# A change to a kernel

A Trainium2 kernel in raw Bass. Each change is traced through the code before it is run; then its result is given, and at the end why.

## The inputs

From the reference program:

~~~python
kernel_name = 'mk_adaln_ffn_d2_seqx_r4_2b4a86'
~~~

The reference program's inputs, by name, type and shape:

~~~text
x: float32 [2, 1024, 256]
fside_16xSxS_0: float32 [16, 1024, 1024]
cond_64: float32 [2, 64]
mask_BxS_bk0: bool [2, 1024]
L0_cond_g_in: float32 [256]
L0_cond_null_attn_bias: float32 [16]
L0_cond_Wq: float32 [256, 1024]
L0_cond_Wkv: float32 [256, 128]
L0_cond_Wo: float32 [1024, 256]
L0_cond_g_out: float32 [256]
L0_ffn_norm_weight: float32 [256]
L0_ffn_router_weight: float32 [16, 256]
L0_ffn_router_bias: float32 [16]
L0_ffn_fc1_weight: float32 [16, 1024, 256]
L0_ffn_fc1_bias: float32 [16, 1024]
L0_ffn_fc2_weight: float32 [16, 256, 1024]
L0_ffn_fc2_bias: float32 [16, 256]
L1_cond_wt: float32 [8, 256]
L1_cond_wg: float32 [8, 64]
L1_cond_w_gate: float32 [8, 256, 128]
L1_cond_w_up: float32 [8, 256, 128]
L1_cond_w_down: float32 [8, 128, 256]
L1_cond_sw_gate: float32 [256, 256]
L1_cond_sw_up: float32 [256, 256]
L1_cond_sw_down: float32 [256, 256]
L1_ffn_w_router: float32 [256, 8]
L1_ffn_w1: float32 [8, 256, 1024]
L1_ffn_b1: float32 [8, 1024]
L1_ffn_w2: float32 [8, 1024, 256]
L1_ffn_b2: float32 [8, 256]
~~~

## The kernel

This version passes the check below. Parts that the changes do not touch are left out, as marked.

~~~python
from contextlib import ExitStack
import concourse.bass as bass
from concourse import mybir
P = 128
F32 = mybir.dt.float32
I32 = mybir.dt.int32
U32 = mybir.dt.uint32
U8 = mybir.dt.uint8
F32R = mybir.dt.float32r
HIGH = -4096
ALU = mybir.AluOpType
ACT = mybir.ActivationFunctionType
AX = mybir.AxisListType.X
ds = bass.ds
B, N, D = 2, 1024, 256
KD = D // P
T = B * N // P
QT = N // P
H, DH = 16, 64
# ... lines 20 to 22 left out
E1, M1 = 8, 128
# ... lines 24 to 38 left out
def bcast(ap, n):
    return ap.unsqueeze(2).to_broadcast([ap.shape[0], ap.shape[1], n])
def repeat(ap, n):
    return ap.unsqueeze(1).to_broadcast([ap.shape[0], n, ap.shape[1]])
def done(n):
    return n + 1
def moe_kernel(nc, x, bias, cond, condT, mask, g_in, null_bias, wq, wkv, wo, g_out, norm_w, rw, rb,
               w1, b1, w2, b2, wt, wg, wgate, wup, wdown, wr, v1, c1, v2, c2, out, upto="end"):
    with ExitStack() as ctx:
        def sem(name):
            return ctx.enter_context(nc.semaphore(name))
        def sb(name, shape, dt=F32, into=ctx):
            return into.enter_context(nc.sbuf_tensor(name, shape, dt))
        def ps(name, shape, into):
            return into.enter_context(nc.psum_tensor(name, shape, F32))
# ... lines 54 to 59 left out
        x_sb = sb("x_sb", [P, T, D])
        ident = sb("ident", [P, P])
# ... lines 62 to 93 left out
        lg_all = sb("lg", [P, T + 1, E0], into=mid)
        LT_all = sb("LT", [E0, B * N + P], into=mid)
        lg, LT = lg_all[:, 0:T], LT_all[:, 0:B * N]
# ... lines 97 to 194 left out
        with ExitStack() as ph:
# ... lines 196 to 223 left out
            pt, pk, pv, pn = [pS[:, n] for n in range(4)]
# ... lines 225 to 252 left out
                def link(ins):
                    steps[0] += 1
                    ins.then_inc(moments, 1)
                    dve.wait_ge(moments, steps[0])
# ... lines 257 to 278 left out
            def keys_values_act(act):
# ... lines 280 to 285 left out
                for half in range(2):
                    rows = slice(half * DH, (half + 1) * DH)
# ... lines 288 to 322 left out
            with nc.Block() as block:
# ... lines 324 to 360 left out
                def _(pe):
# ... lines 362 to 366 left out
                    def route(n):
# ... lines 368 to 441 left out
                def _(act):
                    keys_values_act(act)
                    last = act.alloc_register("act_last")
# ... lines 445 to 451 left out
                    def rows_out(n, to, rows):
                        act.wait_ge(f_step, n * FSTEP + FSTEP)
                        act.dma_start(to, rows).then_inc(row_out, 16)
                    def dead_rows_out(n):
                        with act.If(n < 1):
                            act.wait_ge(f_step, FSTEP)
                            act.dma_start(table[0:B * N, 0:D].rearrange("(t p) d -> p t d", p=P),
                                          repeat(row[:], T)).then_inc(dead_rows, 16)
                    def dead_logits(n):
                        with act.If(n < 1):
                            act.wait_ge(lt_kept, 1)
                            act.activation(lg[:], repeat(lg_all[:, T], T), ACT.Copy).then_inc(dead_kept, 1)
                            act.wait_ge(q_done, done(1))
                            act.activation(LT[:].rearrange("e (t p) -> e t p", p=P), repeat(LT_all[:, B * N:], T),
                                           ACT.Copy).then_inc(dead_kept, 1)
                    def queries(b, qt, nq):
                        root(nq, 9)
                        act.wait_ge(q_proj, nq + 1)
                        for g in range(2):
                            act.activation(qT[:, 4 * g:4 * g + 4].rearrange("p c q -> p (c q)"), pT[:, g], ACT.Copy,
                                           scale=DH ** -0.5).then_inc(q_ready, 1)
                        root(nq, 22)
                        dead_rows_out(nq)
                    def keys(b, qt, kt, nq, nk):
# ... lines 476 to 480 left out
                        def keep(g):
                            act.wait_ge(t_done, nk * 4 + g + 1)
                            if g >= 2:
                                act.wait_ge(pv_done, done(nk * 4 + g - 1))
                            act.activation(PT[:, g % 2].rearrange("p h q -> p (h q)"), pT[:, g % 2], ACT.Copy).then_inc(pt_ready, 1)
# ... lines 486 to 491 left out
                    def after(b, qt, nq, nk):
                        columns(nq)
                        act.wait_ge(ot_done, nq * 2 + 4)
                        act.activation(OT[:, FC // 2:FC].rearrange("p c q -> p (c q)"), pT[:, 1], ACT.Copy).then_inc(ot_high, 1)
# ... lines 496 to 509 left out
                def _(dve):
                    keys_values_dve(dve)
                    def moments_of(at, rows):
                        dve.bn_stats(st6[:], rows).then_inc(f_step, 1)
                        dve.wait_ge(f_step, at + 1)
                        dve.tensor_tensor(mv[:, 1:2], st6[:, 1:2], st6[:, 4:5], ALU.add).then_inc(f_step, 1)
                        dve.tensor_tensor(mv[:, 2:3], st6[:, 1:2], st6[:, 4:5], ALU.subtract).then_inc(f_step, 1)
                        dve.tensor_tensor(mv[:, 4:5], st6[:, 2:3], st6[:, 5:6], ALU.add).then_inc(f_step, 1)
                        dve.wait_ge(f_step, at + 4)
                        dve.tensor_scalar(mv[:, 0:1], mv[:, 1:2], 0.5, None, ALU.mult).then_inc(f_step, 1)
                        dve.tensor_tensor(mv[:, 3:4], mv[:, 2:3], mv[:, 2:3], ALU.mult).then_inc(f_step, 1)
                        dve.tensor_scalar(mv[:, 5:6], mv[:, 4:5], 1.0 / D, EPS, ALU.mult, ALU.add).then_inc(f_step, 1)
                        dve.wait_ge(f_step, at + 7)
                    last = dve.alloc_register("dve_last")
                    dve.reg_mov(last, T)
                    def turned(n):
                        dve.wait_ge(ot_done, 2 * n + 1)
                        dve.tensor_copy(OT[:, 0:FC // 2].rearrange("p c q -> p (c q)"), pT[:, 0]).then_inc(ot_ready, 1)
                    def norms(n, heads_done):
                        at = n * FSTEP
                        dve.wait_ge(o_proj, heads_done)
                        dve.tensor_copy(yr[:], pO[:, 0, 0:D]).then_inc(f_step, 1)
                        dve.wait_ge(f_step, at + 1)
                        moments_of(at + 1, yr[:])
                        dve.scalar_tensor_tensor(mv[:, 5:6], mv[:, 3:4], 0.25, mv[:, 5:6], ALU.mult, ALU.add).then_inc(f_step, 1)
                        dve.wait_ge(f_root, n * 2 + 1)
                        dve.reciprocal(mv[:, 7:8], mv[:, 6:7]).then_inc(f_step, 1)
                        dve.wait_ge(f_step, at + 10)
                        dve.tensor_scalar(yr[:], yr[:], mv[:, 0:1], mv[:, 7:8], ALU.subtract, ALU.mult).then_inc(f_step, 1)
                        dve.wait_ge(f_step, at + 11)
                        dve.tensor_tensor(yr[:], yr[:], go_b[:], ALU.mult).then_inc(f_step, 1)
                        dve.wait_ge(f_step, at + 12)
                        moments_of(at + 12, yr[:])
                        dve.tensor_tensor(mv[:, 4:5], mv[:, 0:1], mv[:, 0:1], ALU.mult).then_inc(f_step, 1)
                        dve.scalar_tensor_tensor(mv[:, 5:6], mv[:, 3:4], 0.25, mv[:, 5:6], ALU.mult, ALU.add).then_inc(f_step, 1)
                        dve.wait_ge(f_step, at + 21)
                        dve.tensor_tensor(mv[:, 5:6], mv[:, 5:6], mv[:, 4:5], ALU.add).then_inc(f_step, 1)
                        dve.wait_ge(f_root, n * 2 + 2)
                        dve.reciprocal(mv[:, 7:8], mv[:, 6:7]).then_inc(f_step, 1)
                        dve.wait_ge(f_step, at + 23)
                        dve.wait_ge(row_out, done(n * 16))
                        dve.scalar_tensor_tensor(row[:], yr[:], mv[:, 7:8], nw_b[:], ALU.mult, ALU.mult).then_inc(f_step, 1)
                    def router(n):
                        dve.wait_ge(lg_done, n + 1)
                        dve.tensor_tensor(lgr[:], pS[:, 1, 0:E0], rb_b[:], ALU.add).then_inc(lg_row, 1)
                    def keep(n):
                        tile = dve.snap(last)
                        dve.wait_ge(lg_row, n + 1)
                        dve.tensor_scalar(lg_all[:, ds(tile, 1)].rearrange("p a e -> p (a e)"), lgr[:], 1.0, None,
                                          ALU.mult).then_inc(lt_kept, 1)
                        dve.wait_ge(lt_done, n + 1)
                        dve.tensor_scalar(LT_all[:, ds(tile * P, P)], pS[0:E0, 2, 0:P], 1.0, None,
                                          ALU.mult).then_inc(q_done, 1)
# ... lines 563 to 621 left out
                    def after(b, qt, nq, nk):
# ... lines 623 to 626 left out
                        dve.tensor_tensor(O[:], O[:], bcast(st[:, RL], DH), ALU.mult).then_inc(o_ready, 1)
# ... lines 628 to 641 left out
        with ExitStack() as picked:
            b1_sb = sb("b1_sb", [P, E0, FC], into=picked)
            b2_sb = sb("b2_sb", [P, E0, D], into=picked)
            with ExitStack() as ph:
# ... lines 646 to 669 left out
                soft, soft_exp, gates_out, step, e_in, chunk_in, lists_in, pe_step, c_step = [
                    sem(n) for n in ("soft", "soft_exp", "gates_out", "pick_step", "e_in", "chunk_in", "lists_in",
# ... lines 672 to 674 left out
                with nc.Block() as block:
                    @block.sync
                    def _(sp):
# ... lines 678 to 681 left out
                        sp.dma_start(table[0:B * N, D:ROW].rearrange("(t p) e -> p t e", p=P), lg[:]).then_inc(gates_out, 16)
# ... lines 683 to 708 left out
                    def _(dve):
                        dve.tensor_reduce(top[:, 0], lg[:], AX, ALU.max).then_inc(soft, 1)
                        dve.wait_ge(soft, 1)
                        dve.tensor_tensor(lg[:], lg[:], bcast(top[:, 0], E0), ALU.subtract).then_inc(soft, 1)
                        dve.wait_ge(soft_exp, 1)
                        dve.tensor_reduce(top[:, 0], lg[:], AX, ALU.add).then_inc(soft, 1)
# ... lines 715 to 717 left out
                        dve.tensor_tensor(lg[:], lg[:], bcast(top[:, 1], E0), ALU.mult).then_inc(soft, 1)
# ... lines 719 to 722 left out
                        def link(ins):
                            put(ins)
                            dve.wait_ge(step, steps[0])
# ... lines 726 to 787 left out
                    def _(act):
                        act.wait_ge(soft, 2)
                        act.activation(lg[:], lg[:], ACT.Exp).then_inc(soft_exp, 1)
                    @block.tensor
                    def _(pe):
# ... lines 793 to 804 left out
                        pe.transpose(pv[:, 2 * P:3 * P], place[:, 1], ident[:]).then_inc(pe_step, 1)
# ... lines 806 to 818 left out
            def expert_phase(tag, src, width, dst, out_width, gidx, sidx, gates, from_row, b1t, b2t, w1t, w2t,
                             experts, act_fn, counts):
                with ExitStack() as ph:
# ... lines 822 to 831 left out
                    (gathered, turned, xt_ready, fc1_done, gelu_done, fc2_done, y_read, yg_ready, scattered, gi_set,
                     si_set, spare_set) = [sem(f"{tag}_{n}") for n in names]
# ... lines 834 to 854 left out
                    with nc.Block() as block:
# ... lines 856 to 868 left out
                        def _(pool):
                            def gather(j, n):
                                pool.tensor_copy(gi[:], gidx[:, ds(j, 1)] if not isinstance(j, int) else gidx[:, j:j + 1]).then_inc(gi_set, 1)
# ... lines 872 to 877 left out
                            pool.wait_ge(turned, 1)
# ... lines 879 to 881 left out
                            def body(j, e, u):
                                pool.wait_ge(turned, j + 2)
# ... lines 884 to 897 left out
                        def _(pe):
                            def turn(j):
# ... lines 900 to 902 left out
                                ins.then_inc(turned, 1)
# ... lines 904 to 922 left out
                        def _(act):
                            def body(j, e, u):
                                act.wait_ge(fc2_done, done(j))
                                for c in range(FC):
                                    if c % 4 == 0:
                                        act.wait_ge(fc1_done, j * 2 + c // 4 + 1)
                                    act.activation(hT[:, c], pH[:, c // 4, (c % 4) * P:(c % 4 + 1) * P], act_fn,
                                                   bias=b1t[:, ds(e, 1), c]).then_inc(gelu_done, 1)
                            per_block(act, "act", body)
                        @block.vector
                        def _(dve):
                            def column(j):
                                dve.wait_ge(turned, j + 1)
# ... lines 936 to 943 left out
                            def body(j, e, u):
# ... lines 945 to 951 left out
                                gate = gates[:, ds(j, 1)]
# ... lines 953 to 958 left out
            expert_phase("m", table[0:B * N, :], ROW, acc0, D + 1, idx, idx, gtab, True, b1_sb, b2_sb, w1, w2,
# ... lines 960 to 965 left out
        lg = sb("lg2", [P, T, E1], into=late)
        oh = sb("oh", [P, 2, T, E1], into=late)
        best2 = sb("best2", [P, 2, T], into=late)
        red = sb("red", [P, 2, T], into=late)
        scr = sb("scr", [P, T, E1], into=late)
        rev = sb("rev", [P, E1], into=late)
        c1_sb = sb("c1_sb", [P, E1, FC], into=late)
        c2_sb = sb("c2_sb", [P, E1, KD], into=late)
        dense = ctx.enter_context(ExitStack())
        xc = sb("xc", [P, T, D], into=dense)
# ... lines 976 to 982 stand in the diff
            link_exp()
            link(dve.tensor_reduce(red[:, 0], lg[:], AX, ALU.add))
            link(dve.reciprocal(red[:, 1], red[:, 0]))
            link(dve.tensor_tensor(lg[:], lg[:], bcast(red[:, 1], E1), ALU.mult))
        def top_two(dve, link):
            for n in range(2):
                link(dve.tensor_reduce(best2[:, n], lg[:], AX, ALU.max))
                link(dve.tensor_tensor(scr[:], lg[:], bcast(best2[:, n], E1), ALU.is_equal))
                link(dve.tensor_tensor(scr[:], scr[:], repeat(rev[:], T), ALU.mult))
                link(dve.tensor_reduce(red[:, 0], scr[:], AX, ALU.max))
# ... lines 993 to 999 stand in the diff
        TC = CH // P
        GW = 2 * KD * M1 + D
        cw = sb("cw", [P, 2, GW], into=dense)
        cw_in = [sem(f"cw_in{u}") for u in range(2)]
        def load_gated(eng, e, u):
            one = ds(e, 1)
            eng.dma_start(cw[:, u, 0:KD * M1].rearrange("p (k m) -> p k m", k=KD),
                          wgate[one].rearrange("a (k p) m -> p (a k) m", p=P)).then_inc(cw_in[u], 16)
            eng.dma_start(cw[:, u, KD * M1:2 * KD * M1].rearrange("p (k m) -> p k m", k=KD),
# ... lines 1009 to 1086 stand in the diff
            f_in, f_step, cond_done, cond_kept, f_exp = [
                sem(f"f_{n}") for n in ("in", "step", "cond_done", "cond_kept", "exp")]
            cparts = sb("cparts", [P, 2, 2, GW], F32R, into=ph)
            spent = sums[:].rearrange("p t d -> p (t d)")
            half = TC * (D + 1)
            hid = spent[:, 0:2 * CH].rearrange("p (u n) -> p u n", u=2)
            ga = spent[:, half:half + CH]
# ... lines 1094 to 1100 stand in the diff
                                        "hid_ready", "hi_ready", "lo_ready", "down_done", "acc_done")]
            def all_steps(eng, body):
                def pair(r, peeled):
                    for u in range(2):
                        for c in range(NCH):
                            body(2 * r + u, (2 * r + u) * NCH + c, u, c, peeled and u == 1)
                pair(0, False)
                with eng.Fori(1, EG // 2 - 1) as r:
                    pair(r, False)
                pair(EG // 2 - 1, True)
            def gated_sync(sp):
                for u in range(RING):
                    load_expert(sp, v1, v2, u, u)
                with sp.Fori(0, EG // 2 - 1) as r:
                    for u in range(2):
                        sp.wait_ge(w_split, 2 * r + u + 1)
                        load_gated(sp, 2 * r + u + 2, u)
                sp.wait_ge(result_set, 16)
            def rest_of_weights(pool, e, u):
                pool.wait_ge(w_kept, e + 1)
                pool.tensor_tensor(cparts[:, u, 1], cw[:, u], cparts[:, u, 0], ALU.subtract).then_inc(w_split, 1)
            def gated_pool(pool):
                def body(e, s, u, c, last):
                    if c == 1 and not last:
# ... lines 1125 to 1127 left out
                    pool.tensor_tensor(hidl[:, c % 2], hid[:, c % 2], hidh[:, c % 2], ALU.subtract).then_inc(lo_ready, 1)
                rest_of_weights(pool, 0, 0)
                all_steps(pool, body)
            def gated_tensor(pe):
                def up(u, c):
                    chunk = slice(c * CH, (c + 1) * CH)
                    for n, pp in enumerate((pG, pU)):
                        for k in range(KD):
                            at = slice((n * KD + k) * M1, (n * KD + k + 1) * M1)
                            for wn, xn in ((0, 1), (1, 0), (0, 0)):
# ... lines 1138 to 1157 stand in the diff
                        for hn, wn in ((hidl, 0), (hidh, 1), (hidh, 0)):
                            ins = pe.matmul(pY[:, c % 2, j // 2, (j % 2) * D:(j % 2 + 1) * D], hn[:, c % 2, j * P:(j + 1) * P],
                                            cparts[:, u, wn, 2 * KD * M1:GW], start=(hn is hidl), stop=(hn is hidh and wn == 0))
                    ins.then_inc(down_done, 1)
                all_steps(pe, body)
            def gated_scalar(act):
                def keep(u, e, arrived):
                    act.wait_ge(cw_in[u], arrived)
                    act.activation(cparts[:, u, 0], cw[:, u], ACT.Copy).then_inc(w_kept, 1)
                def body(e, s, u, c, last):
# ... lines 1168 to 1184 stand in the diff
                    dve.wait_ge(lk_ready, s + 1)
                    if not isinstance(s, int) or s >= 2:
# ... lines 1187 to 1193 stand in the diff
                    dve.wait_ge(down_done, s + 3)
                    dve.wait_ge(acc_done, done(s + 1))
                    for j in range(4):
                        t = 4 * c + j
                        ins = dve.scalar_tensor_tensor(xc[:, t], pY[:, c % 2, j // 2, (j % 2) * D:(j % 2 + 1) * D],
                                                       W[:, t, ds(e, 1)], xc[:, t], ALU.mult, ALU.add)
                    ins.then_inc(acc_done, 1)
                    if isinstance(s, int):
                        gates(s)
                all_steps(dve, body)
            with nc.Block() as block:
                @block.sync
# ... lines 1206 to 1223 stand in the diff
                    gated_sync(sp)
                    sp.wait_ge(acc_done, done(STEPS + 1))
                    sp.dma_start(ytab.rearrange("(t p) d -> p t d", p=P), xc[:]).then_inc(y_out, 16)
                    sp.wait_ge(y_out, 16)
                @block.gpsimd
# ... lines 1229 to 1234 stand in the diff
                @block.vector
                def _(dve):
                    steps = [0]
                    def link(ins):
# ... lines 1239 to 1249 stand in the diff
                        link(dve.tensor_tensor(den[:, 0, ts], den[:, 0, ts], sums[:, ts, D], ALU.add))
# ... lines 1251 to 1272 stand in the diff
                        if s in (1, 3):
                            n = s // 2
                            link(dve.tensor_reduce(best2[:, n], lg[:], AX, ALU.max))
                            link(dve.tensor_tensor(scr[:], lg[:], bcast(best2[:, n], E1), ALU.is_equal))
                            link(dve.tensor_tensor(scr[:], scr[:], repeat(rev[:], T), ALU.mult))
                        if s in (2, 4):
                            n = s // 2 - 1
                            link(dve.tensor_reduce(red[:, 0], scr[:], AX, ALU.max))
                            link(dve.tensor_tensor(oh[:, n], scr[:], bcast(red[:, 0], E1), ALU.is_equal))
                            if n == 0:
                                link(dve.scalar_tensor_tensor(lg[:], oh[:, 0], -4.0, lg[:], ALU.mult, ALU.add))
                        if s == 5:
                            link(dve.tensor_tensor(red[:, 0], best2[:, 0], best2[:, 1], ALU.add))
                            link(dve.tensor_scalar(red[:, 0], red[:, 0], 1e-20, None, ALU.add))
                            link(dve.reciprocal(red[:, 1], red[:, 0]))
                            for n in range(2):
                                link(dve.tensor_tensor(best2[:, n], best2[:, n], red[:, 1], ALU.mult))
                        if s == 6:
# ... lines 1291 to 1327 stand in the diff
        w1h = sb("w1h", [P, 2, KD, F0], F32R, into=late)
        w1l = sb("w1l", [P, 2, KD, F0], F32R, into=late)
        w2h = sb("w2h", [P, 2, FC, D], F32R, into=late)
        w2l = sb("w2l", [P, 2, FC, D], F32R, into=late)
        w_hi, w_lo = sem("w_hi"), sem("w_lo")
        W_ROUND = E0 // RING
        def keep_high(act, e):
            act.wait_ge(w_in[e % RING], 32 * (W_ROUND + 1 + e // RING))
            act.activation(w1h[:, e % 2].rearrange("p k f -> p (k f)"),
                           w1_sb[:, e % RING].rearrange("p k f -> p (k f)"), ACT.Copy).then_inc(w_hi, 1)
            act.activation(w2h[:, e % 2].rearrange("p c d -> p (c d)"),
                           w2_sb[:, e % RING].rearrange("p c d -> p (c d)"), ACT.Copy).then_inc(w_hi, 1)
        def low_first(eng, e, n):
            eng.wait_ge(w_hi, 2 * n + 1)
            eng.tensor_tensor(w1l[:, e % 2].rearrange("p k f -> p (k f)"), w1_sb[:, e % RING].rearrange("p k f -> p (k f)"),
                              w1h[:, e % 2].rearrange("p k f -> p (k f)"), ALU.subtract).then_inc(w_lo, 1)
        def low_second(eng, e, n):
            eng.wait_ge(w_hi, 2 * n + 2)
            eng.tensor_tensor(w2l[:, e % 2].rearrange("p c d -> p (c d)"), w2_sb[:, e % RING].rearrange("p c d -> p (c d)"),
                              w2h[:, e % 2].rearrange("p c d -> p (c d)"), ALU.subtract).then_inc(w_lo, 1)
# ... lines 1348 to 1352 left out
        with ExitStack() as ph:
            before = sb("before", [P, P], into=ph)
# ... lines 1355 to 1361 left out
            at = sb("at", [P, 2, T], into=ph)
# ... lines 1363 to 1371 left out
            (h_const, h_step, h_exp, counted, a_ready, a_used) = [sem(f"h_{n}") for n in (
                "const", "step", "exp", "counted", "a_ready", "a_used")]
            m_ready = sem("h_m_ready")
            b_ready = sem("h_b_ready")
            g_ready = sem("h_g_ready")
            with nc.Block() as block:
# ... lines 1378 to 1398 left out
                    def link(ins):
                        steps[0] += 1
                        ins.then_inc(h_step, 1)
                        dve.wait_ge(h_step, steps[0])
# ... lines 1403 to 1450 left out
                def _(act):
                    act.wait_ge(h_step, 2)
                    act.activation(lg[:], lg[:], ACT.Exp).then_inc(h_exp, 1)
# ... lines 1454 to 1461 left out
                def _(pe):
# ... lines 1463 to 1466 left out
                    for t in range(T):
                        if t % TC == 0:
                            pe.wait_ge(a_ready, 2 * (t // TC) + 2)
                            pe.wait_ge(g_ready, 2 * (t // TC) + 2)
# ... lines 1471 to 1476 left out
        with ExitStack() as ph:
# ... lines 1478 to 1490 left out
            (gathered, turned, xh_ready, x_ready, fc1_done, gelu_done, hh_ready, h_ready, fc2_done, y_biased, y_turned,
             yg_ready, scattered, gi_set, si_set, y_zero) = [sem(f"n_{n}") for n in (
# ... lines 1493 to 1506 left out
            with nc.Block() as block:
# ... lines 1508 to 1516 left out
                def _(pool):
# ... lines 1518 to 1538 left out
                    pool.wait_ge(turned, 1)
                    pool.wait_ge(gathered, 16 * NSUB)
                    gather(1)
                    def body(j, e, first):
                        scatter(j)
                        pool.wait_ge(turned, j + 2)
# ... lines 1545 to 1552 left out
                def _(pe):
                    def turn(j):
# ... lines 1555 to 1559 left out
                        ins.then_inc(turned, 1)
# ... lines 1561 to 1599 left out
                def _(act):
                    def columns(j):
                        act.wait_ge(turned, j + 1)
                        act.activation(xh[:], pX[:, :, 0:WIDE], ACT.Copy).then_inc(xh_ready, 1)
                    columns(0)
                    def body(j, e, first):
                        for c in range(FC):
                            act.wait_ge(fc1_done, j * FC + c + 1)
                            act.activation(h[:, c], pH[:, c % 4, 0:WIDE], ACT.Gelu_apprx_tanh,
                                           bias=c1_sb[:, e, c:c + 1]).then_inc(gelu_done, 1)
# ... lines 1610 to 1615 left out
                def _(dve):
                    def columns(j):
                        dve.wait_ge(xh_ready, j + 1)
                        dve.tensor_tensor(xl[:], pX[:, :, 0:WIDE], xh[:], ALU.subtract).then_inc(x_ready, 1)
# ... lines 1620 to 1628 left out
                    def body(j, e, first):
                        for p in range(FC // 2):
# ... lines 1631 to 1636 left out
                            dve.tensor_tensor(hl[:, two], h[:, two], hh[:, two], ALU.subtract).then_inc(h_ready, 1)
# ... lines 1638 to 1682 left out
~~~

## The check

Each version is built for the chip and then run in the instruction-level simulator with its race detector on. The run must end, and the outputs must be finite and agree with the reference within bounds. A version can fail by a data race, a semaphore race, a deadlock, NaN or inf, wrong values, a read of memory that it has not written, or a refusal by the build. The simulator fills memory that was never written with NaN and refuses most reads of bytes that still belong to an earlier tile.

## Change 1, to the kernel above

~~~diff
--- before.py
+++ after.py
@@ -976,7 +976,6 @@
         late_const = sem("late_const")
         c_late = sem("c_late")
         result_set = sem("result_set")
-        x_split, x_kept = sem("x_split"), sem("x_kept")
         def softmax(dve, link, link_exp):
             link(dve.tensor_reduce(red[:, 0], lg[:], AX, ALU.max))
             link(dve.tensor_tensor(lg[:], lg[:], bcast(red[:, 0], E1), ALU.subtract))
@@ -993,7 +992,6 @@
                 link(dve.tensor_tensor(oh[:, n], scr[:], bcast(red[:, 0], E1), ALU.is_equal))
                 if n == 0:
                     link(dve.scalar_tensor_tensor(lg[:], oh[:, 0], -4.0, lg[:], ALU.mult, ALU.add))
-        x1T = sb("x1T", [P, KD, B * N], into=dense)
         xparts = sb("xparts", [P, 2, KD, B * N], F32R, into=dense)
         NCH, CH = 4, 512
         STEPS = EG * NCH
@@ -1009,78 +1007,73 @@
                           wup[one].rearrange("a (k p) m -> p (a k) m", p=P)).then_inc(cw_in[u], 16)
             eng.dma_start(cw[:, u, 2 * KD * M1:GW], wdown[one].rearrange("a p d -> p (a d)")).then_inc(cw_in[u], 16)
         class Logits:
-            def __init__(self, tag, ph, rows, router, banks, cond_bias=None, shared=None):
-                self.rows, self.router, self.cond_bias = rows, router, cond_bias
-                self.lT = shared.lT if shared else sb(tag + "lT", [E1, 2, CH], into=ph)
-                self.pt = shared.pt if shared else ps(tag + "pt", [P, 2, KD, 512], ph)
-                self.pl, self.pb = banks[:, 0:2], banks[:, 2]
-                self.row_ready, self.turned, self.low_ready, self.high_ready, self.lg_done, self.lt_ready, self.back = [
-                    sem(tag + n) for n in ("row_ready", "turned", "low_ready", "high_ready", "lg_done", "lt_ready", "back")]
+            def __init__(self, tag, rows, router, router_low, places, banks, lT, cond_bias=None):
+                self.rows, self.router, self.router_low, self.cond_bias, self.lT = rows, router, router_low, cond_bias, lT
+                self.places, self.pl, self.pb = places, banks[:, 0:2], banks[:, 2]
+                self.turned, self.high, self.low, self.lg_done, self.lt_ready, self.back, self.taken = [
+                    sem(tag + n) for n in ("turned", "high", "low", "lg_done", "lt_ready", "back", "taken")]
+            def pe_turn(self, pe, c):
+                for k in range(KD):
+                    for i in range(TC):
+                        ins = pe.transpose(self.places[c][:, k, i * P:(i + 1) * P],
+                                           self.rows[:, TC * c + i, k * P:(k + 1) * P], ident[:])
+                ins.then_inc(self.turned, 1)
+            def act_high(self, act, c):
+                at = slice(CH * c, CH * c + CH)
+                act.wait_ge(self.turned, c + 1)
+                act.activation(xparts[:, 0, :, at], self.places[c], ACT.Copy).then_inc(self.high, 1)
+            def dve_low(self, dve, c):
+                at = slice(CH * c, CH * c + CH)
+                dve.wait_ge(self.high, c + 1)
+                dve.tensor_tensor(xparts[:, 1, :, at], self.places[c], xparts[:, 0, :, at], ALU.subtract).then_inc(self.low, 1)
             def pe_logits(self, pe, c):
-                pe.wait_ge(self.low_ready, c + 1)
-                pe.wait_ge(self.high_ready, c + 1)
-                for k in range(KD):
-                    ins = pe.matmul(self.pl[0:E1, c % 2], self.router[:, k], x1T[:, k, c * CH:(c + 1) * CH],
-                                    start=(k == 0), stop=(k == KD - 1))
+                pe.wait_ge(self.router_low, 1)
+                pe.wait_ge(self.low, c + 1)
+                if c >= 2:
+                    pe.wait_ge(self.lt_ready, c - 1)
+                at = slice(CH * c, CH * c + CH)
+                for n in range(2):
+                    for k in range(KD):
+                        ins = pe.matmul(self.pl[0:2 * E1, c % 2], self.router[:, k], xparts[:, n, k, at],
+                                        start=(n == 0 and k == 0), stop=(n == 1 and k == KD - 1))
                 ins.then_inc(self.lg_done, 1)
+            def act_keep(self, act, c):
+                act.wait_ge(self.lg_done, c + 1)
+                if c >= 2:
+                    act.wait_ge(self.back, c - 1)
+                bias = 0.0 if self.cond_bias is None else self.cond_bias[:, c * CH // N:c * CH // N + 1]
+                act.activation(self.lT[:, c % 2], self.pl[0:2 * E1, c % 2], ACT.Identity, bias=bias).then_inc(self.lt_ready, 1)
             def pe_back(self, pe, c):
                 pe.wait_ge(self.lt_ready, c + 1)
                 for i in range(TC):
                     t = TC * c + i
-                    ins = pe.transpose(self.pb[:, t * E1:(t + 1) * E1], self.lT[:, c % 2, i * P:(i + 1) * P],
-                                       ident[0:E1, 0:E1])
+                    ins = pe.transpose(self.pb[:, t * 2 * E1:(t + 1) * 2 * E1], self.lT[:, c % 2, i * P:(i + 1) * P],
+                                       ident[0:2 * E1, 0:2 * E1])
                 ins.then_inc(self.back, 1)
-            def tensor(self, pe, rows_are, logits_may, back_may):
-                for c in range(NCH):
-                    rows_are(c)
-                    if c >= 2:
-                        pe.wait_ge(self.low_ready, c - 1)
-                        pe.wait_ge(self.high_ready, c - 1)
-                    for k in range(KD):
-                        for i in range(TC):
-                            ins = pe.transpose(self.pt[:, c % 2, k, i * P:(i + 1) * P],
-                                               self.rows[:, TC * c + i, k * P:(k + 1) * P], ident[:])
-                        ins.then_inc(self.turned, 1)
-                    if c == 1:
-                        logits_may()
-                    if c >= 1:
-                        self.pe_logits(pe, c - 1)
-                    if c == 2:
-                        back_may()
-                    if c >= 2:
-                        self.pe_back(pe, c - 2)
-                self.pe_logits(pe, NCH - 1)
-                self.pe_back(pe, NCH - 2)
-                self.pe_back(pe, NCH - 1)
-            def scalar(self, act, between=None):
-                def keep(c):
-                    act.wait_ge(self.lg_done, c + 1)
-                    if c >= 2:
-                        act.wait_ge(self.back, c - 1)
-                    bias = 0.0 if self.cond_bias is None else self.cond_bias[:, c * CH // N:c * CH // N + 1]
-                    act.activation(self.lT[:, c % 2], self.pl[0:E1, c % 2], ACT.Identity, bias=bias).then_inc(self.lt_ready, 1)
-                for c in range(NCH):
-                    act.wait_ge(self.turned, 2 * c + 1)
-                    act.activation(x1T[:, 0, c * CH:(c + 1) * CH], self.pt[:, c % 2, 0], ACT.Copy).then_inc(self.low_ready, 1)
-                    if c >= 1:
-                        keep(c - 1)
-                    if between:
-                        between(c)
-                keep(NCH - 1)
-            def vector_half(self, dve, c):
-                dve.wait_ge(self.turned, 2 * c + 2)
-                dve.tensor_copy(x1T[:, 1, c * CH:(c + 1) * CH], self.pt[:, c % 2, 1]).then_inc(self.high_ready, 1)
+            def dve_logits(self, dve):
+                both = self.pb[:, 0:T * 2 * E1].rearrange("p (t n e) -> p t n e", n=2, e=E1)
+                dve.wait_ge(self.back, NCH)
+                dve.tensor_copy(lg[:], both[:, :, 0]).then_inc(self.taken, 1)
+                dve.wait_ge(self.taken, 1)
+                return dve.tensor_tensor(lg[:], lg[:], both[:, :, 1], ALU.add)
         with ExitStack() as ph:
             sums = sb("sums", [P, T, D + 1], into=ph)
             den = sb("den", [P, 2, T], into=ph)
             wt_sb = sb("wt_sb", [P, KD, E1], into=ph)
-            wg_sb = sb("wg_sb", [DH, E1], into=ph)
+            wg_sb = sb("wg_sb", [DH, 2 * E1], into=ph)
             cT = sb("cT", [DH, B], into=ph)
-            cond_bias = sb("cond_bias", [E1, B], into=ph)
+            cond_bias = sb("cond_bias", [2 * E1, B], into=ph)
             low_banks = ps("low_banks", [P, 4, 512], ph)
-            route = Logits("f_", ph, x_sb, wt_sb, low_banks, cond_bias)
+            turned_in = ps("turned_in", [P, 2, KD, 512], ph)
             wr_sb = sb("wr_sb", [P, KD, E1], into=ph)
-            second = Logits("h_", ph, xc, wr_sb, low_banks, None, route)
+            routers = sb("routers", [P, 2, KD, 2 * E1], F32R, into=ph)
+            lT = sb("lT", [2 * E1, 2, CH], into=ph)
+            wt_low, wr_low = sem("f_wt_low"), sem("f_wr_low")
+            halves_at = [turned_in[:, c] for c in range(2)]
+            route = Logits("f_", x_sb, routers[:, 0], wt_low, halves_at + [low_banks[:, 0:2], low_banks[:, 2:4]],
+                           low_banks, lT, cond_bias)
+            second = Logits("h_", xc, routers[:, 1], wr_low, 2 * halves_at, low_banks, lT)
+            row_ready, router_high, lg_kept = sem("f_row_ready"), sem("f_router_high"), sem("f_lg_kept")
             y_out = sem("y_out")
             pc = low_banks[:, 3]
             sums_in = [sem(f"f_sums_in{c}") for c in range(NCH)]
@@ -1094,7 +1087,7 @@
             lk = spent[:, half + CH:half + 2 * CH]
             hidh = sb("hidh", [P, 2, CH], F32R, into=ph)
             hidl = sb("hidl", [P, 2, CH], F32R, into=ph)
-            pG, pU = route.pt[:, :, 0], route.pt[:, :, 1]
+            pG, pU = turned_in[:, :, 0], turned_in[:, :, 1]
             pY = low_banks[:].rearrange("p (a b) n -> p a b n", a=2)
             w_kept, w_split, up_done, ga_ready, lk_ready, hid_ready, hi_ready, lo_ready, down_done, acc_done = [
                 sem(f"d_{n}") for n in ("w_kept", "w_split", "up_done", "ga_ready", "lk_ready",
@@ -1138,20 +1131,43 @@
                                 ins = pe.matmul(pp[:, c % 2], cparts[:, u, wn, at], xparts[:, xn, k, chunk],
                                                 start=(k == 0 and (wn, xn) == (0, 1)), stop=(k == KD - 1 and (wn, xn) == (0, 0)))
                     ins.then_inc(up_done, 1)
+                def rows_are(c):
+                    pe.wait_ge(row_ready, TC * c + TC)
+                for c in range(2):
+                    rows_are(c)
+                    route.pe_turn(pe, c)
                 pe.wait_ge(w_kept, 1)
                 pe.wait_ge(w_split, 1)
-                for c in range(2):
-                    pe.wait_ge(x_split, c + 1)
-                    pe.wait_ge(x_kept, c + 1)
-                    up(0, c)
-                pe.wait_ge(x_split, NCH)
-                pe.wait_ge(x_kept, NCH)
+                pe.wait_ge(route.low, 1)
+                up(0, 0)
+                rows_are(2)
+                route.pe_turn(pe, 2)
+                pe.wait_ge(route.low, 2)
+                up(0, 1)
+                rows_are(3)
+                pe.wait_ge(cond_kept, 1)
+                route.pe_turn(pe, 3)
                 def body(e, s, u, c, last):
                     if not (last and c >= NCH - 2):
                         if c == NCH - 2:
                             pe.wait_ge(w_split, e + 2)
+                        if isinstance(s, int) and s < 2:
+                            pe.wait_ge(route.low, s + 3)
                         pe.wait_ge(hid_ready, s + 1)
                         up(u if c < NCH - 2 else 1 - u, (c + 2) % NCH)
+                    if isinstance(s, int) and s == 0:
+                        pe.wait_ge(route.low, 3)
+                        for n in range(NCH):
+                            route.pe_logits(pe, n)
+                            if n >= 1:
+                                pe.wait_ge(route.low, NCH)
+                                route.pe_back(pe, n - 1)
+                        route.pe_back(pe, NCH - 1)
+                    if isinstance(s, int) and s == 1:
+                        pe.wait_ge(lg_kept, 1)
+                    if last and c == NCH - 1:
+                        pe.wait_ge(acc_done, done(STEPS - NCH + 1))
+                        second.pe_turn(pe, 0)
                     pe.wait_ge(lo_ready, s + 1)
                     pe.wait_ge(acc_done, done(s))
                     for j in range(4):
@@ -1168,17 +1184,22 @@
                     act.wait_ge(up_done, s + 1)
                     act.wait_ge(lk_ready, s)
                     act.activation(ga[:], pG[:, c % 2], ACT.Copy).then_inc(ga_ready, 1)
+                    opening = isinstance(s, int) and s < 2
+                    if opening:
+                        route.act_high(act, s + 2)
                     if c == 1 and not last:
                         act.wait_ge(down_done, done(s))
                         keep(1 - u, e + 1, (s - (u * NCH + c)) * 6 + (48 if u == 0 else 96))
                     act.wait_ge(hid_ready, s + 1)
                     act.wait_ge(down_done, done(s))
                     act.activation(hidh[:, c % 2], hid[:, c % 2], ACT.Copy).then_inc(hi_ready, 1)
-                    if isinstance(s, int) and s == 0:
-                        act.wait_ge(f_step, 3 * NCH + 3)
+                    if isinstance(s, int) and s == 1:
+                        for n in range(NCH):
+                            route.act_keep(act, n)
+                        act.wait_ge(f_step, 3 * NCH + 2)
                         act.activation(lg[:], lg[:], ACT.Exp, scale=0.5).then_inc(f_exp, 1)
                 all_steps(act, body)
-            def gated_vector(dve, gates):
+            def gated_vector(dve, gates, link):
                 def hidden(s, at):
                     dve.wait_ge(ga_ready, s + 1)
                     dve.scalar_tensor_tensor(lk[:], ga[:], 0.01, ga[:], ALU.mult, ALU.max).then_inc(lk_ready, 1)
@@ -1187,7 +1208,13 @@
                         dve.wait_ge(lo_ready, s - 1)
                     dve.tensor_tensor(hid[:, at], lk[:], pU[:, at], ALU.mult).then_inc(hid_ready, 1)
                 hidden(0, 0)
+                route.dve_low(dve, 2)
                 hidden(1, 1)
+                route.dve_low(dve, 3)
+                route.dve_logits(dve).then_inc(lg_kept, 1)
+                dve.wait_ge(lg_kept, 1)
+                link(dve.tensor_reduce(red[:, 0], lg[:], AX, ALU.max))
+                link(dve.tensor_tensor(lg[:], lg[:], bcast(red[:, 0], E1), ALU.subtract))
                 def body(e, s, u, c, last):
                     if not (last and c >= NCH - 2):
                         hidden(s + 2, c % 2)
@@ -1206,18 +1233,14 @@
                 def _(sp):
                     sp.sem_inc(acc_done, 1)
                     sp.sem_inc(down_done, 2)
-                    sp.dma_start(wt_sb[:], wt).then_inc(f_in, 16)
-                    sp.dma_start(wg_sb[:], wg).then_inc(f_in, 16)
-                    sp.dma_start(cT[:], condT).then_inc(f_in, 16)
-                    sp.dma_start(wr_sb[:], wr).then_inc(f_in, 16)
                     for c in range(NCH):
                         sp.dma_start(sums[:, TC * c:TC * c + TC],
                                      acc0[CH * c:CH * (c + 1), :].rearrange("(t p) d -> p t d", p=P)).then_inc(sums_in[c], 16)
+                    load_gated(sp, 1, 1)
+                    sp.dma_start(wr_sb[:], wr).then_inc(f_in, 16)
                     sp.dma_start(c1_sb[:], c1).then_inc(c_late, 16)
                     sp.dma_start(c2_sb[:], c2).then_inc(c_late, 16)
-                    for u in range(2):
-                        load_gated(sp, u, u)
-                    sp.wait_ge(route.row_ready, T)
+                    sp.wait_ge(row_ready, T)
                     sp.dma_start(result.rearrange("(t p) d -> p t d", p=P), x_sb[:]).then_inc(result_set, 16)
                     sp.wait_ge(f_in, 64)
                     sp.wait_ge(c_late, 32)
@@ -1229,6 +1252,7 @@
                 def _(pool):
                     pool.iota(rev[:], pattern=[[-1, E1]], base=E1, channel_multiplier=0,
                               allow_small_or_imprecise_dtypes=True).then_inc(late_const, 1)
+                    pool.memset(wg_sb[:, E1:2 * E1], 0.0).then_inc(late_const, 1)
                     pool.memset(W[:, :, 0:EG - E1], 1.0).then_inc(late_const, 1)
                     pool.memset(xc[:], 0.0).then_inc(acc_done, 1)
                     gated_pool(pool)
@@ -1239,11 +1263,7 @@
                         steps[0] += 1
                         ins.then_inc(f_step, 1)
                         dve.wait_ge(f_step, steps[0])
-                    def low_part(c):
-                        at = slice(CH * c, CH * c + CH)
-                        dve.wait_ge(x_kept, c + 1)
-                        dve.tensor_tensor(xparts[:, 1, :, at], x1T[:, :, at], xparts[:, 0, :, at], ALU.subtract).then_inc(x_split, 1)
-                    for c in range(NCH):
+                    def add_in(c):
                         ts = slice(TC * c, TC * c + TC)
                         dve.wait_ge(sums_in[c], 16)
                         link(dve.tensor_scalar(den[:, 0, ts], sums[:, ts, D], 0.0, None, ALU.is_le))
@@ -1251,22 +1271,24 @@
                         link(dve.reciprocal(den[:, 1, ts], den[:, 0, ts]))
                         for t in range(TC * c, TC * c + TC):
                             dve.scalar_tensor_tensor(x_sb[:, t], sums[:, t, 0:D], den[:, 1, t:t + 1], x_sb[:, t],
-                                                     ALU.mult, ALU.add).then_inc(route.row_ready, 1)
-                        if c >= 1:
-                            route.vector_half(dve, c - 1)
-                        if c >= 2:
-                            low_part(c - 2)
-                    route.vector_half(dve, NCH - 1)
-                    low_part(NCH - 2)
-                    low_part(NCH - 1)
-                    dve.wait_ge(route.back, NCH)
-                    link(dve.tensor_copy(lg[:].rearrange("p t e -> p (t e)"), route.pb[:, 0:T * E1]))
-                    link(dve.tensor_reduce(red[:, 0], lg[:], AX, ALU.max))
-                    link(dve.tensor_tensor(lg[:], lg[:], bcast(red[:, 0], E1), ALU.subtract))
+                                                     ALU.mult, ALU.add).then_inc(row_ready, 1)
+                    def router_parts(n, weights, low):
+                        dve.wait_ge(router_high, n + 1)
+                        dve.tensor_tensor(routers[:, n, :, E1:2 * E1], weights[:], routers[:, n, :, 0:E1],
+                                          ALU.subtract).then_inc(low, 1)
+                    add_in(0)
+                    add_in(1)
+                    route.dve_low(dve, 0)
+                    add_in(2)
+                    route.dve_low(dve, 1)
+                    add_in(3)
+                    dve.wait_ge(row_ready, T)
+                    router_parts(0, wt_sb, wt_low)
+                    router_parts(1, wr_sb, wr_low)
                     def gates(s):
                         if s == 0:
                             dve.wait_ge(f_exp, 1)
-                            dve.wait_ge(late_const, 2)
+                            dve.wait_ge(late_const, 3)
                             link(dve.tensor_reduce(red[:, 0], lg[:], AX, ALU.add))
                             link(dve.reciprocal(red[:, 1], red[:, 0]))
                             link(dve.tensor_tensor(lg[:], lg[:], bcast(red[:, 1], E1), ALU.mult))
@@ -1291,37 +1313,56 @@
                             link(dve.tensor_tensor(scr[:], oh[:, 0], bcast(best2[:, 0], E1), ALU.mult))
                             link(dve.tensor_tensor(lg[:], oh[:, 1], bcast(best2[:, 1], E1), ALU.mult))
                             link(dve.tensor_tensor(W[:, :, EG - E1:EG], scr[:], lg[:], ALU.add))
-                    gated_vector(dve, gates)
+                    gated_vector(dve, gates, link)
                     for c in range(NCH):
-                        second.vector_half(dve, c)
-                    dve.wait_ge(second.back, NCH)
-                    link(dve.tensor_copy(lg[:].rearrange("p t e -> p (t e)"), second.pb[:, 0:T * E1]))
+                        second.dve_low(dve, c)
+                    link(second.dve_logits(dve))
                 @block.scalar
                 def _(act):
+                    act.dma_start(wt_sb[:], wt).then_inc(f_in, 16)
+                    act.dma_start(wg_sb[:, 0:E1], wg).then_inc(f_in, 16)
+                    act.dma_start(cT[:], condT).then_inc(f_in, 16)
+                    load_gated(act, 0, 0)
                     act.wait_ge(cond_done, 1)
-                    act.activation(cond_bias[:], pc[0:E1, 0:B], ACT.Copy).then_inc(cond_kept, 1)
+                    act.activation(cond_bias[:], pc[0:2 * E1, 0:B], ACT.Copy).then_inc(cond_kept, 1)
                     act.wait_ge(cond_kept, 1)
-                    def keep_high(c):
-                        at = slice(CH * c, CH * c + CH)
-                        act.wait_ge(route.low_ready, c + 1)
-                        act.wait_ge(route.high_ready, c + 1)
-                        act.activation(xparts[:, 0, :, at], x1T[:, :, at], ACT.Copy).then_inc(x_kept, 1)
                     act.wait_ge(cw_in[0], 48)
                     act.activation(cparts[:, 0, 0], cw[:, 0], ACT.Copy).then_inc(w_kept, 1)
-                    route.scalar(act, lambda c: keep_high(c - 1) if c >= 1 else None)
-                    keep_high(NCH - 1)
+                    for c in range(2):
+                        route.act_high(act, c)
+                    act.wait_ge(f_in, 64)
+                    for n, weights in enumerate((wt_sb, wr_sb)):
+                        act.activation(routers[:, n, :, 0:E1], weights[:], ACT.Copy).then_inc(router_high, 1)
                     gated_scalar(act)
-                    second.scalar(act)
+                    for c in range(NCH):
+                        second.act_high(act, c)
+                        if c >= 1:
+                            second.act_keep(act, c - 1)
+                    second.act_keep(act, NCH - 1)
                 @block.tensor
                 def _(pe):
-                    pe.wait_ge(f_in, 64)
-                    pe.matmul(pc[0:E1, 0:B], wg_sb[:], cT[:], start=True, stop=True).then_inc(cond_done, 1)
-                    route.tensor(pe, lambda c: pe.wait_ge(route.row_ready, TC * c + TC), lambda: None, lambda: None)
+                    pe.wait_ge(f_in, 48)
+                    pe.wait_ge(late_const, 3)
+                    pe.matmul(pc[0:2 * E1, 0:B], wg_sb[:], cT[:], start=True, stop=True).then_inc(cond_done, 1)
                     gated_tensor(pe)
                     def sums_are(s):
                         pe.wait_ge(acc_done, done(s + 2))
-                    second.tensor(pe, lambda c: sums_are(STEPS - NCH + c), lambda: sums_are(STEPS - 2),
-                                  lambda: sums_are(STEPS - 1))
+                    sums_are(STEPS - NCH + 1)
+                    second.pe_turn(pe, 1)
+                    sums_are(STEPS - 2)
+                    second.pe_logits(pe, 0)
+                    pe.wait_ge(second.low, 1)
+                    second.pe_turn(pe, 2)
+                    second.pe_logits(pe, 1)
+                    sums_are(STEPS - 1)
+                    second.pe_back(pe, 0)
+                    pe.wait_ge(second.low, 2)
+                    second.pe_turn(pe, 3)
+                    second.pe_logits(pe, 2)
+                    second.pe_back(pe, 1)
+                    second.pe_logits(pe, 3)
+                    second.pe_back(pe, 2)
+                    second.pe_back(pe, 3)
         if upto == "y":
             return
         dense.close()
~~~

### Trace

1. Hunks in order.
 - `x_split`, `x_kept` and `x1T` go.
 - `Logits` is rewritten: `pe_turn`, `act_high`, `dve_low`, `pe_logits`, `act_keep`, `pe_back`, `dve_logits`. Its semaphores are `turned, high, low, lg_done, lt_ready, back, taken`. Logits now use F32R `xparts` and `routers`.
 - Buffers: `wg_sb` [64,16], `cond_bias` [16,2], new `turned_in`, `routers`, `lT`, `row_ready`, `router_high`, `lg_kept`.
 - `pG`, `pU` become views of `turned_in`.
 - `gated_tensor` interleaves turns, `up`, logits and the first turn of `second`.
 - `gated_scalar` adds `act_high(s+2)` and `act_keep`; the wait becomes `3 * NCH + 2`.
 - `gated_vector` adds `dve_low` and the logits.
 - sync: the loads of `wt`, `wg`, `cT` and expert 0 leave for the scalar queue; `wr` stays.
 - pool: a memset of `wg_sb[:, E1:2*E1]`, so `late_const` reaches 3.
 - vector, scalar and tensor bodies are rearranged; the tensor engine now waits `f_in` 48.

2. Space and operands. `x1T` frees 2*2048*4 = 16 KiB per partition, while `routers` adds 256 bytes and `lT` stays 4 KiB. PSUM is 4 banks of `low_banks` plus 4 of `turned_in`, which makes 8. `dve_low` and `dve_logits` each have one PSUM input and one SBUF input, as the Trainium skill requires for VectorE. `pb` holds 16*16 = 256 fp32 columns in one bank. Nothing here is refused on the printed lines.

3. Do the opening turns clobber live banks? `places` for c = 0, 1 are `turned_in[:, 0]` and `[:, 1]`; for c = 2, banks 0-1; for c = 3, banks 2-3. Bank 3 is also `pc`; `pe.wait_ge(cond_kept, 1)` precedes turn 3. `up(0, 0)` overwrites `turned_in[:, 0]` after `route.low` 1, and `dve_low(0)` itself waited `high` 1, so both readers are done. `up(0, 1)` waits `low` 2 likewise. Closed.

4. `sums` is reused as `hid`, `ga` and `lk`. half = 4*257 = 1028, so `hid` (0-1024) lies in chunk 0, and `ga`, `lk` (1028-2052) lie in chunk 1. The first `ga` write waits `up_done` 1, which follows `rows_are(1)`, i.e. `row_ready` 8, after the last read of chunk 1. Ordered.

5. Can step 0 deadlock?
 - Scalar s=0: `ga`, then `act_high(2)` (`turned` 3, given before the loop), then `hidh`.
 - Vector: `hidden(0)`, `dve_low(2)`, `hidden(1)`, `dve_low(3)`, then `back` 4.
 - Scalar s=1: `act_high(3)` and `hidh` precede `act_keep(0..3)`; `down_done` starts at 2, so done(1)=2 passes.
 - Tensor s=0: logits 0, logits 1, `low` 4, back 0 (`lt_ready` 1), logits 2 (`lt_ready` 1), back 1, logits 3 (`lt_ready` 2), back 2, back 3.
 - `act_keep(2)` needs `back` 1 and `act_keep(3)` needs `back` 2; both were issued earlier than the waits that depend on them.

 The chain advances. `link` gives 3 per chunk, 12, plus reduce and subtract, 14, equal to `3 * NCH + 2`.

6. Banks after the logits. `down(0)` writes banks 0-1 after back 3, which waited `lt_ready` 4, so every `act_keep` read is complete. `down(1)` writes banks 2-3 after `lg_kept` 1, attached to the second read of `pb`; the first read carries `taken` and was waited on. No collision.

7. Is `second.pe_turn(pe, 0)` too early? `acc_done` is 2 initially (sync and pool), so after step s it is s+3. The printed wait, done(STEPS-3) = STEPS-2, proves only step STEPS-5, while chunk 0 needs step STEPS-4. However, the tensor queue already passed `pe.wait_ge(acc_done, done(s))` at s = STEPS-2, value STEPS-1, which is step STEPS-4. The bank `turned_in[:, 0]` was last read for `hidden(STEPS-2)`, covered by `lo_ready` STEPS-1 in that same trip. The line in the body closes the suspicion.

8. The tail of `second`. Turn 1 waits acc of STEPS-3. Logits 0 and 1 into banks 0-1 wait acc of STEPS-2, back 0 into bank 2 waits acc of STEPS-1, and turns 2 and 3 wait `low` 1 and 2. Scalar order is high 0, 1, keep 0, high 2, keep 1, high 3, keep 2, 3. High 3 needs turn 4, which follows back 0 needing `lt_ready` 1 from keep 0. No cycle. `lT` is shared, but route's reads ended at step 0.

9. First writers of `wg_sb` and `cT`. The scalar queue issues `wt_sb`, `wg_sb[:, 0:E1]` and `cT`, each `.then_inc(f_in, 16)`. Sync issues `sp.dma_start(wr_sb[:], wr).then_inc(f_in, 16)`. The reader has `pe.wait_ge(f_in, 48)`, then `pe.wait_ge(late_const, 3)`, then the matmul on `wg_sb[:]` and `cT[:]`. Does 48 name the three scalar loads? Four loads add up to 64, and any three make 48. Is `wr` held behind the wait? Sync runs two `sem_inc`, four `sums` loads, `load_gated(sp, 1, 1)` and then `wr`, with no wait among these lines. Nothing orders `wr` after the tensor engine's wait.

10. Could queue order save it? `wr` is issued after seven sync DMAs, but issue on one queue says nothing about scalar's loads finishing. The Trainium skill's DMA page states that nothing orders DMAs across the 16 engines and that completion is not FIFO per issuing engine. It also warns that DMAs in flight sharing one semaphore can fill each other's count. So `wt`, `wg` and `wr` may give 48 while `cT` is still in flight, and partial counts mix too. `late_const` 3 covers only pool's memsets. The old wait was 64, for all four. This one stays open.

11. Remaining places. Scalar's `f_in` 64 before `routers` and sync's 64 are full sums, hence sound. `cw_in[0]` takes expert 0 from the scalar queue and later loads only after `w_split`; 48 is exact there. `late_const` has a single writer in this phase, and 3 covers all three memset/iota increments.

12. Forecast: bank reuse, step waits and counts hold as traced. The one open place is `pe.wait_ge(f_in, 48)`, which increments of different DMAs on two queues can meet. It exists on every schedule as a semaphore with an ambiguous wait, and it is met at the phase's first matmul. Stale `wg_sb` or `cT` data would only be its consequence, so a semaphore race report is expected ahead of a data race.

Verdict before the run: it fails with a semaphore race (chance of passing: 9 in 100).

### Result

The version failed with a semaphore race.

~~~text
SemaphoreRace: PE (I-3940) waits for semaphore $213 f_in >= 48, which can be met by Activation (I-3685) (incremented it to 16), Activation (I-3686) (incremented it to 32), Activation (I-3687) (incremented it to 48) and also by Activation (I-3686) (incremented it to 32), Activation (I-3687) (incremented it to 48), SP (I-2896) (incremented it to 64): on hardware the wait may pass after either.
~~~

## Trying a fix

Steps 9 and 10 found it: PE (I-3940) waits `f_in` >= 48, which Activation's three loads or two of them with SP (I-2896), the `wr` load, can meet. The repair must count all four, 64, as the other two `f_in` waits do. `wr` is issued without a wait.

~~~diff
--- before.py
+++ after.py
@@ -1342,5 +1342,5 @@
                 @block.tensor
                 def _(pe):
-                    pe.wait_ge(f_in, 48)
+                    pe.wait_ge(f_in, 64)
                     pe.wait_ge(late_const, 3)
                     pe.matmul(pc[0:2 * E1, 0:B], wg_sb[:], cT[:], start=True, stop=True).then_inc(cond_done, 1)
~~~

Four loads of 16 make exactly 64, so the wait passes only after `wg_sb[:, 0:E1]` and `cT` have landed, whichever load ends last. No load depends on the tensor engine, hence no cycle through `cond_done`. Semaphore and space totals stay. The remaining risk is a second fault hidden behind this early stop, in the interleaved turns, `route` logits or the tail of `second`; their printed waits recount soundly. Chance of passing: 85 in 100.

The patched version passed the check.

The run confirms that the full count of 64 ends the report on `f_in`, and no second fault showed; the patched version was not run on a chip. The patch cures the fault. It gives up the matmul's start before `wr_sb` lands. "The repair must count all four, 64" is too strong: a separate semaphore for the `wr` load, with the two later waits split to match, would also make 48 exact.

## Why change 1 failed

The deciding rule comes from the message and the code: a wait must not be satisfiable by different sets of increments. Before the change four loads also shared `f_in`, but the tensor engine waited for all 64, so no load could stand in for another.

A chip is exposed as well: the Trainium skill's DMA page says DMAs are not ordered across engines and that in-flight DMAs sharing a semaphore can fill each other's count. The matmul could then read `wg_sb` or `cT` before it lands; not run. In the mixed set that the message names, only one load is missing, likely `wt_sb`, which this matmul does not read.

The trace in hindsight. The forecast was right. Step 9 decided it, step 10 added the queue-order rule, and step 12 named the ambiguous wait as the first fault. Step 11 holds too: the other `f_in` waits were full sums, and they stand untouched. The patched version keeps the turns, bank reuse, `acc_done` counts and `f_step` 14 of steps 3 to 8 and passed, so the simulator raised nothing against them. The trace named no second fault.

To carry over. When a semaphore wait is below the total of the DMAs that increment it, list every DMA on that semaphore. If a load outside the count, from the same queue or another, is ordered neither after the wait nor after the increments that the wait counts, the count does not say which loads have landed.
